# A change to a kernel

A Trainium2 kernel in raw Bass. Each change is traced through the code before it is run; then its result is given, and at the end why.

## The inputs

From the reference program:

~~~python
kernel_name = 'mk_decoder_preln_d1_seqx_r8_65db7a'
~~~

The reference program's inputs, by name, type and shape:

~~~text
x: float32 [16, 64, 512]
ctx_4096: float32 [16, 64, 512]
L0_attn_w_q: float32 [512, 4096]
L0_attn_w_k: float32 [512, 1024]
L0_attn_w_v: float32 [512, 1024]
L0_attn_w_o: float32 [4096, 512]
L0_attn_w_lq: float32 [512, 128]
L0_attn_w_lk: float32 [128, 4096]
L0_attn_w_lv: float32 [512, 4096]
L0_attn_w_lo: float32 [4096, 512]
L0_xattn_Wq: float32 [512, 64]
L0_xattn_Wk: float32 [512, 64]
L0_xattn_Wv: float32 [512, 64]
L0_xattn_Wo: float32 [64, 512]
L0_xattn_bo: float32 [64]
L0_xattn_g: float32 [1, 64, 1]
L0_ffn_w_gate: float32 [1376, 512]
L0_ffn_w_up: float32 [1376, 512]
L0_ffn_w_down: float32 [512, 1376]
L0_ffn_ri_in: int32 [512]
L0_ffn_ri_mid: int32 [1376]
~~~

## The kernel

This version passes the check below. Parts that the changes do not touch are left out, as marked.

~~~python
from contextlib import ExitStack
import numpy as np
import concourse.bass as bass
from concourse import mybir
P = 128
BATCH, SEQ, DM = 16, 64, 512
TOK = BATCH * SEQ
NT = TOK // P
KT = DM // P
HEADS, KVH, HD = 32, 8, 128
GROUP = HEADS // KVH
HB = 2 * GROUP
# ... lines 13 to 25 left out
def shape_constants():
# ... lines 27 to 34 left out
    c[64:128, C_SIN:C_SIN + SEQ] = -sin / WS
    q = np.arange(P) % SEQ
    c[:, C_MASK:C_MASK + SEQ] = np.where(np.arange(SEQ)[None, :] <= q[:, None], 0.0, -1e30)
    p = np.arange(P)
    c[:, C_ONES:C_ONES + 32] = (p[:, None] // 64 == np.arange(32)[None, :] % 2)
# ... lines 40 to 45 stand in the diff
    def link(self, instruction):
        self.mark(instruction)
        self.wait()
    def mark(self, instruction):
        self.n += 1
        instruction.then_inc(self.sem, 1)
    def wait(self):
        self.engine.wait_ge(self.sem, self.base + self.n)
    def enter(self, start, it, per_body):
        self.base, self.n = it * per_body + start, 0
def layernorm_stats(dve, chain, nc, X, st, mv, rs):
    for t in range(NT):
        chain.link(nc.vector.bn_stats(st[:, t, :], X[:, t, :]))
    for t in range(NT):
        chain.mark(nc.vector.bn_aggr(mv[:, t, :], st[:, t, :]))
    chain.wait()
    return nc.vector.tensor_scalar(rs[:, :], mv[:, :, 1], EPS, None, ALU.add)
def attention_phase(nc, X, const, const_in, x_in, w_q, w_k, w_v, w_o, w_lq, w_lk, w_lv, w_lo, sem):
    with ExitStack() as ctx:
        def sb(name, shape, dt=F32):
            return ctx.enter_context(nc.sbuf_tensor(name, shape, dt))
        def ps(name, shape, dt=F32):
            return ctx.enter_context(nc.psum_tensor(name, shape, dt))
# ... lines 69 to 76 left out
        mv = sb("mv", [P, NT, 2])
        rs = sb("rs", [P, NT])
# ... lines 79 to 90 left out
        qT = sb("qT", [P, 2, TOK])
# ... lines 92 to 100 left out
        xn = s_sb[:, :, :].rearrange("p a b -> p (a b)").rearrange("p (a b) -> p a b", a=2)
# ... lines 102 to 105 left out
        S = ps("S", [P, 2 * NT, SEQ])
        TB = [ps(f"TB{i}", [P, 4, P]) for i in range(2)]
        OB = [ps(f"OB{i}", [P, HALF]) for i in range(2)]
        x_loaded, const_loaded, wlq_loaded = sem("x_loaded"), sem("const_loaded"), sem("wlq_loaded")
        w_loaded = [sem("w_loaded0"), sem("w_loaded1")]
        kv_loaded, o_loaded = sem("kv_loaded"), sem("o_loaded")
        dve_own, pool_own, act_own = sem("dve_own"), sem("pool_own"), sem("act_own")
        var_ready, root_ready, xn_ready = sem("var_ready"), sem("root_ready"), sem("xn_ready")
        xt_psum, xt_hi, xt_lo = sem("xt_psum"), sem("xt_hi"), sem("xt_lo")
        wlq_hi, wlq_lo, lq_psum, lq_hi, lq_lo = (sem(n) for n in ("wlq_hi", "wlq_lo", "lq_psum", "lq_hi", "lq_lo"))
        wt_hi, wt_lo, kv_hi, kv_lo, o_hi, o_lo = (sem(n) for n in ("wt_hi", "wt_lo", "kv_hi", "kv_lo", "o_hi", "o_lo"))
        pj_full, pj_free = sem("pj_full"), sem("pj_free")
        q_evac, lk_evac, k_evac = sem("q_evac"), sem("lk_evac"), sem("k_evac")
        q_roped, lk_roped, k_roped = sem("q_roped"), sem("lk_roped"), sem("k_roped")
        s_full, shifted, exp_done, pbd_ready = sem("s_full"), sem("shifted"), sem("exp_done"), sem("pbd_ready")
        t_full, t_free = sem("t_full"), sem("t_free")
        b_full, b_free, a_hi = sem("b_full"), sem("b_free"), sem("a_hi")
        pbd_zeroed = sem("pbd_zeroed")
# ... lines 124 to 137 left out
        def _(sp):
            def load_head(par, n):
                sp.dma_start(w_raw[:, par, 0:KT, :], wq_v[:, :, bass.ts(n, P)]).then_inc(w_loaded[par], 16)
                sp.dma_start(w_raw[:, par, KT, :], w_lk[:, bass.ts(n, P)]).then_inc(w_loaded[par], 16)
                sp.dma_start(w_raw[:, par, KT + 1:NW, :], wlv_v[:, :, bass.ts(n, P)]).then_inc(w_loaded[par], 16)
            def load_kv(g):
                sp.dma_start(kv_raw[:, 0:KT, :], wk_v[:, :, bass.ts(g, P)]).then_inc(kv_loaded, 16)
                sp.dma_start(kv_raw[:, KT:, :], wv_v[:, :, bass.ts(g, P)]).then_inc(kv_loaded, 16)
            def load_o(g, part):
                src = (wo_v, wlo_v)[part]
                sp.dma_start(o_raw[:, :, :], src[:, bass.ts(g, GROUP), :]).then_inc(o_loaded, 16)
            sp.dma_start(X[:, :, :], x_in.rearrange("(t p) n -> p t n", p=P)).then_inc(x_loaded, 16)
            sp.dma_start(wlq_raw[:, :, :], w_lq.rearrange("(k p) n -> p k n", p=P)).then_inc(wlq_loaded, 16)
# ... lines 151 to 154 left out
            def body(it, last):
                for h in range(HB):
                    if not (last and h >= HB - 2):
                        sp.wait_ge(wt_hi, it * HB + h + 1)
                        sp.wait_ge(wt_lo, it * HB + h + 1)
                        load_head(h % 2, it * HB + h + 2)
                    g = h // 4
                    if h % 4 == 0 and not (last and g == 1):
                        sp.wait_ge(kv_hi, it * 2 + g + 1)
                        sp.wait_ge(kv_lo, it * 2 + g + 1)
                        load_kv(it * 2 + g + 1)
                    if h % 4 == 1 or (h % 4 == 2 and not (last and g == 1)):
                        sp.wait_ge(o_hi, it * 4 + 2 * g + h % 4)
                        sp.wait_ge(o_lo, it * 4 + 2 * g + h % 4)
                        load_o(it * 2 + g + h % 4 - 1, h % 4 % 2)
# ... lines 170 to 173 left out
        def _(act):
# ... lines 175 to 181 left out
            act.sem_inc(t_free, 2)
# ... lines 183 to 188 left out
            act.wait_ge(var_ready, 1)
            nc.scalar.activation(rs[:, :], rs[:, :], ACT.Sqrt).then_inc(root_ready, 1)
            for t in range(NT):
                act.wait_ge(xt_psum, t + 1)
                hi_of(XT[:, 0, :, t * P:(t + 1) * P], TB[t % 2][:, :, :], 1.0).then_inc(xt_hi, 1)
# ... lines 194 to 218 left out
            def body(it, last):
                for h in range(HB):
                    n = it * HB + h
                    more = not (last and h == HB - 1)
                    base = it * PJ_BODY + PJ_PRO
                    k = pj_base(h)
                    if more and h % 4 == 3:
                        kv_steps(base, k, (h // 4 + 1) % 2, it * 2 + h // 4 + 1)
                        k += 4
                    if more:
                        act.wait_ge(q_roped, n + 1)
                        take(base, k, q_raw[:, 0:HALF], 1.0)
                    act.wait_ge(shifted, n + 1)
                    nc.scalar.activation(s_sb[:, :, :], s_sb[:, :, :], ACT.Exp, scale=SCALE).then_inc(exp_done, 1)
                    if more:
                        take(base, k + 1, q_raw[:, HALF:], 1.0)
                        act.wait_ge(lk_roped, n + 1)
                        take(base, k + 2, lk_raw[:, 0:HALF], 1.0)
                        take(base, k + 3, lk_raw[:, HALF:], 1.0)
                        take(base, k + 4, lv[:, (h + 1) % 2, 0:4, :], 1 / WS)
                    if not (last and h >= HB - 2):
                        act.wait_ge(w_loaded[h % 2], (it * (HB // 2) + h // 2 + 2) * 48)
                        hi_of(w16[:, h % 2, 0], w_raw[:, h % 2]).then_inc(wt_hi, 1)
                    if h % 4 == 1:
                        g = h // 4
                        if not (last and g == 1):
                            act.wait_ge(kv_loaded, (it * 2 + g + 2) * 32)
                            hi_of(kv16[:, 0], kv_raw[:, :]).then_inc(kv_hi, 1)
                    if h % 4 in (1, 2):
                        part = h % 4 - 1
                        act.wait_ge(o_loaded, (it * 4 + 2 * (h // 4) + part + 1) * 16)
                        hi_of(o16[:, 0, part * GROUP:(part + 1) * GROUP], o_raw[:, :]).then_inc(o_hi, 1)
                    for j in range(4):
                        act.wait_ge(t_full, it * T_BODY + 4 * h + j + 1)
                        nc.scalar.activation(pT[:, 4 * j:4 * j + 4, :], TB[j % 2][:, :, :], ACT.Copy)\
                            .then_inc(t_free, 1)
                    for j in range(4):
                        if j == 2 and more:
                            take(base, k + 5, lv[:, (h + 1) % 2, 4:8, :], 1 / WS)
                        act.wait_ge(b_full, it * B_BODY + b_base(h) + j + 1)
                        kt = (h % 4) + GROUP * (j // 2)
                        hi_of(aT[:, 0, kt, (j % 2) * HALF:(j % 2 + 1) * HALF], OB[j % 2][:, :], 1.0)\
                            .then_inc(a_hi, 1)
# ... lines 262 to 265 left out
        def _(pool):
# ... lines 267 to 278 left out
            def body(it, last):
                own.enter(3, it, 3 * HB)
                for h in range(HB):
                    if last and h == HB - 1:
                        break
                    k = pj_base(h) + (4 if h % 4 == 3 else 0) + 4
                    pool.wait_ge(pj_free, it * PJ_BODY + PJ_PRO + 2 + k)
                    pool.wait_ge(lk_roped, it * HB + h + 1)
                    pool.wait_ge(s_full, it * HB + h + 1)
                    rope(lkT[:, (h + 1) % 2, :], lk_raw[:, :], lk_roped)
# ... lines 289 to 292 left out
        def _(dve):
# ... lines 294 to 343 left out
            def body(it, last):
                own.enter(PRO, it, D_BODY)
                for h in range(HB):
                    n = it * HB + h
                    more = not (last and h == HB - 1)
# ... lines 349 to 394 left out
                    if h % 4 == 3:
                        for t in range(NT):
                            dve.wait_ge(b_full, it * B_BODY + b_base(h) + 4 + t + 1)
                            nc.vector.scalar_tensor_tensor(X[:, t, :], OB[t % 2][:, :], 1 / WS, X[:, t, :],
                                                           ALU.mult, ALU.add).then_inc(b_free, 1)
# ... lines 400 to 407 left out
        def _(pe):
# ... lines 409 to 423 left out
            for t in range(NT):
                pe.wait_ge(xn_ready, t + 1)
# ... lines 426 to 467 left out
            def body(it, last):
                for h in range(HB):
# ... lines 470 to 472 left out
                    more = not (last and h == HB - 1)
# ... lines 474 to 494 left out
                    for j in range(4):
                        pe.wait_ge(t_free, it * T_BODY + 4 * h + j + 1)
# ... lines 497 to 499 left out
                    for j in range(4):
# ... lines 501 to 503 left out
                        if j < 2:
                            pe.wait_ge(t_free, it * T_BODY + 4 * h + 2 * j + 2 + 2)
# ... lines 506 to 518 left out
            with pe.Fori(0, ITERS - 1) as it:
                body(it, False)
            body(ITERS - 1, True)
def cross_phase(nc, X, const, const_in, ctx_in, ctxT_in, WqT, WkT, Wv, WoT, bo, gain, sem):
    with ExitStack() as stack:
        def sb(name, shape, dt=F32):
            return stack.enter_context(nc.sbuf_tensor(name, shape, dt))
        def ps(name, shape, dt=F32):
            return stack.enter_context(nc.psum_tensor(name, shape, dt))
        CH = SEQ
        XH, XD = 8, 64
        HID = XH * XD
        JT = HID // P
        NN = DM // P
        ident = const[:, C_ID:C_ID + P]
        const_x = sb("x_const", [P, C_END - C_ONES])
        ones2 = const_x[:, 0:32]
        pick2 = const_x[:, 32:32 + P]
# ... lines 537 to 543 stand in the diff
        w_raw = sb("x_wraw", [P, 2, HID])
        w16 = sb("x_w16", [P, 2, 2, HID], F16)
        wv_sb = sb("x_wv", [64, XH, CH])
        wo_sb = sb("x_wo", [64, XH, CH])
        U = sb("x_U_sb", [64, HID])
        bo_sb = sb("x_bias", [P, 1])
        g_raw = sb("x_graw", [P, 1])
        g8 = sb("x_g8", [P, 1])
        ct = sb("x_ct", [P, 2, NN, CH])
        kmax = sb("x_kmax", [P, 2, JT])
        knmax = sb("x_knmax", [P, 2, JT])
        ksum = sb("x_ksum", [P, 2, JT])
        krec = sb("x_krec", [P, JT])
        ek = sb("x_ek", [P, 2, JT, DM])
        eT = sb("x_eT", [P, NN, HID])
        qmax = sb("x_qmax", [P, NN, XH])
        qsum = sb("x_qsum", [P, 2, NN, XH])
        qs = sb("x_qs", [P, 2, NN, HID])
        qT = sb("x_qT", [P, JT, DM])
# ... lines 563 to 569 stand in the diff
        QB = [ps(f"x_QB{i}", [P, DM]) for i in range(2)]
# ... lines 571 to 581 stand in the diff
        def _(sp):
            sp.dma_start(w_raw[0:64, 0, :], WqT).then_inc(s["wqk_loaded"], 16)
# ... lines 584 to 590 stand in the diff
                sp.dma_start(bo_sb[64 * r:64 * r + 64, :], bo.rearrange("(c o) -> c o", o=1)).then_inc(s["small_loaded"], 16)
                sp.dma_start(g_raw[64 * r:64 * r + 64, :], gain.rearrange("a c o -> (a c) o")).then_inc(s["small_loaded"], 16)
            sp.dma_start(const_x[:, :], const_in[:, C_ONES:C_END]).then_inc(s["const2"], 16)
            def load_ct(par, b):
                src = ctxT_in[bass.ds(b, 1), :, :].rearrange("o (k p) c -> p (o k) c", p=P)
                sp.dma_start(ct[:, par], src).then_inc(ct_loaded[par], 16)
            load_ct(0, 0)
            load_ct(1, 1)
            with sp.Fori(0, NT - 1) as it:
                for par in range(2):
                    sp.wait_ge(s["g_full"], it * 2 + par + 1)
                    load_ct(par, it * 2 + par + 2)
        @block.scalar
        def _(act):
            def copy(dst, src, scale=1.0):
                return nc.scalar.activation(dst, src, ACT.Copy, scale=scale)
            act.sem_inc(s["k_free"], 2)
# ... lines 608 to 626 stand in the diff
                                     bias=knmax[:, par, j:j + 1],
                                     accum_out=ksum[:, par, j:j + 1]).then_inc(s["k_free"], 1)
            def q_exp(n, par, half):
                act.wait_ge(s["q_free"], n * NN + 2 * half + 2 + 2)
# ... lines 631 to 636 stand in the diff
            for j in range(JT):
# ... lines 638 to 656 stand in the diff
                        transposed(n, 4 + k, qT[:, k, :].rearrange("p (a b) -> p a b", b=P))
                    if more:
                        q_exp(n + 1, 1 - par, 1)
# ... lines 660 to 673 stand in the diff
                pool.wait_ge(s["qrec_ready"], n * 2 + half + 1)
                c = slice(2 * half, 2 * half + 2)
# ... lines 676 to 683 stand in the diff
                        norm(it * 2 + par + 1, 1 - par, 0)
                        norm(it * 2 + par + 1, 1 - par, 1)
            with pool.Fori(0, NT - 1) as it:
                body(it, False)
            body(NT - 1, True)
        @block.vector
        def _(dve):
            own = Chain(dve, s["own"])
            dve.sem_inc(s["q_free"], 2)
            dve.sem_inc(s["y_free"], 1)
            dve.sem_inc(s["mt_ready"], 1)
            dve.sem_inc(s["bc_free"], 2)
            ins = layernorm_stats(dve, own, nc, X, st, mv, rs)
            ins.then_inc(s["var_ready"], 1)
# ... lines 698 to 724 stand in the diff
                nc.vector.tensor_scalar(knmax[:, par, j:j + 1], kmax[:, par, j:j + 1], -1 / WS, None,
                                        ALU.mult).then_inc(s["kneg_ready"], 1)
            def q_shift(n, par, i):
                dve.wait_ge(s["q_full"], n * NN + i + 1)
                v3 = QB[i % 2][:, :].rearrange("p (h d) -> p h d", d=XD)
                own.link(nc.vector.tensor_reduce(qmax[:, i, :], v3, AX.X, ALU.max))
                nc.vector.tensor_tensor(qs[:, par, i, :].rearrange("p (h d) -> p h d", d=XD), v3,
                                        qmax[:, i, :].unsqueeze(2).to_broadcast([P, XH, XD]),
                                        ALU.subtract).then_inc(s["q_free"], 1)
            def q_sum(n, par, half):
                dve.wait_ge(s["q_exp"], n * 2 + half + 1)
                c = slice(2 * half, 2 * half + 2)
                v3 = qs[:, par, c, :].rearrange("p a (h d) -> p (a h) d", d=XD)
                r2 = qsum[:, par, c, :].rearrange("p a h -> p (a h)")
                own.link(nc.vector.tensor_reduce(r2, v3, AX.X, ALU.add))
                nc.vector.reciprocal(r2, r2).then_inc(s["qrec_ready"], 1)
            for j in range(JT):
                k_max(0, 0, j)
            for i in range(NN):
                q_shift(0, 0, i)
                if i % 2:
# ... lines 746 to 752 stand in the diff
                    more = not (last and par == 1)
                    if more:
                        k_max(n + 1, 1 - par, 0)
# ... lines 756 to 766 stand in the diff
                    dve.wait_ge(s["m_full"], n + 1)
                    for r in range(2):
                        c = slice(64 * r, 64 * r + 64)
                        ins = nc.vector.tensor_tensor(
                            MT[c, :, :], GB[c, :].rearrange("p (j a o) -> p j a o", a=2, o=CH)[:, :, r, :],
                            krec[c, :].unsqueeze(2).to_broadcast([64, JT, CH]), ALU.mult)
# ... lines 773 to 793 stand in the diff
                own.mark(nc.vector.tensor_tensor(X[:, t, :], X[:, t, :], scaled[:, t % 2, :], ALU.add))
            own.wait()
        @block.tensor
        def _(pe):
            pe.wait_ge(s["wvo_loaded"], 32)
            for h in range(XH):
                ins = nc.tensor.matmul(GB[0:64, h * CH:(h + 1) * CH], wv_sb[:, h, :], wo_sb[:, h, :],
# ... lines 801 to 809 stand in the diff
                    ins = nc.tensor.matmul(KB[j % 2][:, :], w16[:, 1, a, j * P:(j + 1) * P], mov,
# ... lines 811 to 816 stand in the diff
                    ins = nc.tensor.matmul(QB[i % 2][:, :], stat, w16[:, 0, a, :], start=(a == 0), stop=(a == 1))
                ins.then_inc(s["q_full"], 1)
            def k_transposes(n, par, k):
                pe.wait_ge(s["t_free"], n * 8 + k + 1)
                for j in range(JT):
                    ins = nc.tensor.transpose(TB[k % 2][:, j, :], ek[:, par, j, k * P:(k + 1) * P], ident)
                ins.then_inc(s["t_full"], 1)
            def q_transposes(n, par, k):
                pe.wait_ge(s["t_free"], n * 8 + 4 + k + 1)
                for i in range(NN):
                    ins = nc.tensor.transpose(TB[k % 2][:, i, :], qs[:, par, i, k * P:(k + 1) * P], ident)
# ... lines 828 to 837 stand in the diff
                    if more:
                        k_proj(n + 1, 0)
# ... lines 840 to 845 stand in the diff
                    if more:
                        k_proj(n + 1, 2)
# ... lines 848 to 853 stand in the diff
                    for k in range(NN):
                        ins = nc.tensor.matmul(GB[0:64, :], ct[:, par, k, :], eT[:, k, :],
                                               start=(k == 0), stop=(k == NN - 1))
                    ins.then_inc(s["g_full"], 1)
                    pe.wait_ge(s["q_normed"], n * 2 + 2)
                    q_transposes(n, par, 0)
                    q_transposes(n, par, 1)
                    pe.wait_ge(s["gt_ready"], n + 1)
                    for j in range(JT):
                        ins = nc.tensor.matmul(GB[:, j * P:(j + 1) * P], GT[:, j * P:(j + 1) * P],
                                               U[:, j * P:(j + 1) * P], start=True, stop=True)
# ... lines 865 to 895 stand in the diff
SPLIT = 128
FP8_MAX = 448.0
GSCALE = 448.0 * 6.0
TINY = 1e-8
# ... lines 900 to 902 left out
RMAX = bass.bass_isa.ReduceOp.max
# ... lines 904 to 909 left out
def weight_phase(nc, const, w16, wd16, wT, wdT, scratch, ri_in_cols, ri_mid_cols, ri_mid_last, sem):
    with ExitStack() as stack:
        def sb(name, shape, dt=F32):
            return stack.enter_context(nc.sbuf_tensor(name, shape, dt))
        def ps(name, shape, dt=F32):
            return stack.enter_context(nc.psum_tensor(name, shape, dt))
# ... lines 916 to 930 left out
        AB = [ps(f"p_AB{i}", [P, DM]) for i in range(4)]
        BB = [ps(f"p_BB{i}", [P, 2, KT, P], F16) for i in range(4)]
        idx_loaded, g_in, g_down = sem("p_idx_loaded"), [sem("p_g_in0"), sem("p_g_in1")], sem("p_g_down")
        stored = [[sem(f"p_stored{m}{r}") for r in range(4)] for m in range(2)]
        g_mid = [sem("p_g_mid0"), sem("p_g_mid1")]
        a_full, a_read, rounded, q_ready, own_sem = (sem("p_a_full"), sem("p_a_read"), sem("p_rounded"),
                                                     sem("p_q_ready"), sem("p_own"))
        hi_ready, lo_ready, id_ready = sem("p_hi_ready"), sem("p_lo_ready"), sem("p_id_ready")
        b_full, b_act, b_dve = sem("p_b_full"), sem("p_b_act"), sem("p_b_dve")
# ... lines 940 to 967 left out
        def _(pool):
# ... lines 969 to 972 left out
            for m in range(2):
                for k in range(KT):
                    pool.indirect_dma_start(
                        out=gathered[:, m, k * FF:(k + 1) * FF], out_offset=None, in_=wT[m][:, :],
                        in_offset=bass.IndirectOffsetOnAxis(ap=idx_in[:, k:k + 1], axis=0)).then_inc(g_in[m], 16)
            for i in range(FT):
                n = rows_of(i)
                pool.indirect_dma_start(
                    out=down[0:n, i, :], out_offset=None, in_=wdT[:, :],
                    in_offset=bass.IndirectOffsetOnAxis(ap=idx_mid[0:n, i:i + 1], axis=0)).then_inc(g_down, 16)
            def gather_halves(m, i):
# ... lines 984 to 988 left out
                pool.indirect_dma_start(
                    out=halves[m][0:n, i].rearrange("p a k -> p (a k)"), out_offset=None, in_=scratch[m][:, :],
                    in_offset=bass.IndirectOffsetOnAxis(ap=idx_mid[0:n, i:i + 1], axis=0)).then_inc(g_mid[m], 16)
            for j in range(NQ):
                n, w, dst = shape_of(j)
                pool.wait_ge(hi_ready, j + 1)
                nc.gpsimd.tensor_tensor(dst[1], quant[0:n, j % RING, 0:w], dst[0], ALU.subtract).then_inc(lo_ready, 1)
# ... lines 996 to 1001 left out
        def _(sp):
            for j, (m, i) in enumerate(ROWS):
                n = rows_of(i)
                sp.wait_ge(lo_ready, j + 1)
# ... lines 1006 to 1053 left out
        def _(act):
# ... lines 1055 to 1062 left out
            def back(b):
                if b % 2 == 0:
                    bank, dst = back_banks(b)
# ... lines 1066 to 1080 left out
        def _(dve):
            own = Chain(dve, own_sem)
            def ratios(j):
                n, w, dst = shape_of(j)
                nb = w // QB16
                bank = blocks(AB[j % 4][0:n, 0:w])
# ... lines 1087 to 1103 left out
            def back(b):
                if b % 2:
                    bank, dst = back_banks(b)
# ... lines 1107 to 1126 left out
def feed_forward_phase(nc, X, const, const_in, w16, wd16, ri_in, out, sem):
    with ExitStack() as stack:
        def sb(name, shape, dt=F32):
            return stack.enter_context(nc.sbuf_tensor(name, shape, dt))
        def ps(name, shape, dt=F32):
            return stack.enter_context(nc.psum_tensor(name, shape, dt))
# ... lines 1133 to 1141 left out
        mv = sb("f_mv", [P, NT, 2])
        rs = sb("f_rs", [P, NT])
# ... lines 1144 to 1147 left out
        xn = sb("f_xn", [P, 2, DM])
# ... lines 1149 to 1176 left out
        TB = [ps(f"f_TB{i}", [P, 4, P]) for i in range(3)]
        GA = [ps(f"f_GA{i}", [P, DM]) for i in range(2)]
        UA = [ps(f"f_UA{i}", [P, DM]) for i in range(2)]
        YB = ps("f_YB", [P, DM])
# ... lines 1181 to 1195 left out
        def _(pool):
# ... lines 1197 to 1205 left out
            def body(t, last):
                if not last:
                    over_scale(t + 1)
                pool.wait_ge(s["m_ready"], t + 1)
                h = row(H[:, bass.ds(t, 1), 0:WP])
                own.link(nc.gpsimd.tensor_tensor(h, h, mm[:, 0:WP], ALU.add))
                own.link(nc.gpsimd.tensor_tensor(h, h, mm[:, 0:WP], ALU.subtract))
                if t >= 1:
                    pool.wait_ge(s["ht_full"], t * 3)
                hb = H[:, bass.ds(t, 1), 0:WP].rearrange("p o (b e) -> p (o b) e", e=QB16)
                nc.gpsimd.tensor_tensor(blocks(hq[:, 0:WP]), hb,
                                        spread(row(hs[:, 2, bass.ds(t, 1), 0:WP // QB16]), P, WP // QB16),
                                        ALU.mult).then_inc(s["hp_ready"], 1)
# ... lines 1219 to 1223 left out
        def _(act):
            def copy(dst, src, scale=1.0):
                return nc.scalar.activation(dst, src, ACT.Copy, scale=scale)
# ... lines 1227 to 1237 left out
            def body(t, last):
                for c in range(NC):
                    if c == NC - 1 and not last:
                        high(t + 1)
                    act.wait_ge(s["gu_full"], t * NC + c + 1)
                    nc.scalar.activation(th[:, c % 2, :], GA[c % 2][:, 0:CW], ACT.Tanh, scale=0.5 / WS)\
                        .then_inc(s["th_ready"], 1)
# ... lines 1245 to 1255 left out
        def _(dve):
# ... lines 1257 to 1319 left out
            def hidden(t, c):
# ... lines 1321 to 1326 left out
                if c % 2:
# ... lines 1328 to 1330 left out
                    nc.vector.tensor_reduce(row(hmax[:, bass.ds(t, 1), (c - 1) * CW // QB16:(c + 1) * CW // QB16]),
                                            hb, AX.X, ALU.max, apply_absolute_value=True).then_inc(s["max_ready"], 1)
            def body(t, last):
                own.enter(PRO, t, BODY)
                if not last:
                    token_ratios(t + 1)
                hidden(t, 0)
                if not last:
                    token_rounding()
                hidden(t, 1)
                if not last:
                    token_products(t + 1)
                hidden(t, 2)
                if not last:
                    a_lo(t + 1)
                hidden(t, 3)
                assert last or own.n == BODY, (own.n, BODY)
# ... lines 1348 to 1365 left out
            def x_add(t):
                dve.wait_ge(s["y_full"], t + 1)
# ... lines 1368 to 1377 left out
            def quantise(t, before):
# ... lines 1379 to 1404 left out
                nc.vector.scalar_tensor_tensor(hq[:, FF - SPLIT:], res[:, :], gm[:, 1:2], hq[:, FF - SPLIT:],
                                               ALU.mult, ALU.add).then_inc(s["hq_ready"], 1)
# ... lines 1407 to 1415 left out
        def _(pe):
            PASSES = ((0, 0), (0, 1), (1, 0))
            for t in range(NT):
                pe.wait_ge(s["xn_ready"], t + 1)
# ... lines 1420 to 1459 left out
            def transpose_hidden(t):
                pe.wait_ge(s["hq_ready"], t + 1)
                pe.wait_ge(s["hp_ready"], t + 1)
                for c in range(3):
                    for i in range(4 * c, min(4 * c + 4, FT)):
                        n = rows_of(i)
                        ins = nc.tensor.transpose(TB[c][0:n, i - 4 * c, :], hq[:, i * P:i * P + n], ident)
                    ins.then_inc(s["ht_full"], 1)
            def down_product(t, first):
                pe.wait_ge(s["ht_lo"], t * 3 + 3)
                if not first:
                    pe.wait_ge(s["y_read"], t)
                for i in range(FT):
                    n = rows_of(i)
                    for q, (a, b) in enumerate(PASSES):
                        ins = nc.tensor.matmul(YB[:, :], hT[0:n, a, i, :], wd16[0:n, b, i, :],
                                               start=(i == 0 and q == 0), stop=(i == FT - 1 and q == 2))
                ins.then_inc(s["y_full"], 1)
            transpose_hidden(0)
            down_product(0, True)
            transpose_hidden(1)
            with pe.Fori(2, NT) as t:
# ... lines 1482 to 1489 stand in the diff
    with ExitStack() as ctx:
        def sem(name):
            return ctx.enter_context(nc.semaphore(name))
        X = ctx.enter_context(nc.sbuf_tensor("X", [P, NT, DM], F32))
        const = ctx.enter_context(nc.sbuf_tensor("const", [P, C_COMMON], F32))
        attention_phase(nc, X, const, const_in, x_in, w_q, w_k, w_v, w_o, w_lq, w_lk, w_lv, w_lo, sem)
        cross_phase(nc, X, const, const_in, ctx_in, ctxT_in, x_WqT, x_WkT, x_Wv, x_WoT, x_bo, x_g, sem)
        w16 = ctx.enter_context(nc.sbuf_tensor("w16_ffn", [P, 2, 2, KT, FF], F16))
        wd16 = ctx.enter_context(nc.sbuf_tensor("wd16_ffn", [P, 2, FT, DM], F16))
        weight_phase(nc, const, w16, wd16, (w_gateT, w_upT), w_downT, scratch, ri_in_cols, ri_mid_cols, ri_mid_last, sem)
        feed_forward_phase(nc, X, const, const_in, w16, wd16, ri_in, out, sem)
# ... lines 1501 to 1530 left out
~~~

## The check

Each version is built for the chip and then run in the instruction-level simulator with its race detector on. The run must end, and the outputs must be finite and agree with the reference within bounds. A version can fail by a data race, a semaphore race, a deadlock, NaN or inf, wrong values, a read of memory that it has not written, or a refusal by the build. The simulator fills memory that was never written with NaN and refuses most reads of bytes that still belong to an earlier tile.

## Change 1, to the kernel above

~~~diff
--- before.py
+++ after.py
@@ -40,6 +40,8 @@
     c[:, C_PICK:C_PICK + P] = (p[:, None] % 32 == p[None, :] // 64)
     c[:, C_IOTA:C_IOTA + KT] = p[:, None] + P * np.arange(KT)[None, :]
     return c
+def row(ap):
+    return ap.rearrange("p o n -> p (o n)")
 class Chain:
     def __init__(self, engine, sem):
         self.engine, self.sem, self.base, self.n = engine, sem, 0, 0
@@ -537,7 +539,7 @@
         st = sb("x_st", [P, NT, 6])
         mv = sb("x_mv", [P, NT, 2])
         rs = sb("x_rs", [P, NT])
-        xn = sb("x_xn", [P, 2, DM])
+        xn = sb("x_xn", [P, DM])
         ctx_raw = sb("x_ctx", [P, NT, DM])
         XS = sb("x_XS", [P, BATCH, DM], F16)
         CS = sb("x_CS", [P, BATCH, DM], F16)
@@ -563,7 +565,7 @@
         GT = sb("x_GT", [64, HID])
         MT = sb("x_MT", [P, JT, CH])
         y = sb("x_y", [P, NT, DM])
-        sq = sb("x_sq", [P, 2, DM])
+        sq = sb("x_sq", [P, NT, DM])
         root = sb("x_root", [P, 2, DM])
         scaled = sb("x_scaled", [P, 2, DM])
         KB = [ps(f"x_KB{i}", [P, DM]) for i in range(2)]
@@ -571,11 +573,12 @@
         TB = [ps(f"x_TB{i}", [P, 4, P]) for i in range(2)]
         GB = ps("x_GB", [P, DM])
         YB = ps("x_YB", [P, DM])
-        names = ("ctx_loaded wqk_loaded wvo_loaded small_loaded own var_ready root_ready xn_ready xs_hi xs_lo cs_hi cs_lo "
+        names = ("wqk_loaded wvo_loaded small_loaded own var_ready root_ready xn_ready xs_hi xs_lo cs_hi cs_lo "
                  "wqk_hi wqk_lo u_full u_ready k_full k_free kneg_ready ek_ready q_full q_free q_exp "
                  "qrec_ready q_normed t_full t_free g_full gt_ready m_full mt_ready y_full y_free sq_ready "
                  "ss_full rec_ready bc_full bc_free ssroot_ready const2").split()
         s = {n: sem("x_" + n) for n in names}
+        ctx_loaded = [sem(f"x_ctx_loaded{t}") for t in range(NT)]
         ct_loaded = [sem("x_ct_loaded0"), sem("x_ct_loaded1")]
         block = stack.enter_context(nc.Block())
         @block.sync
@@ -584,7 +587,8 @@
             sp.dma_start(w_raw[64:128, 0, :], WqT).then_inc(s["wqk_loaded"], 16)
             sp.dma_start(w_raw[0:64, 1, :], WkT).then_inc(s["wqk_loaded"], 16)
             sp.dma_start(w_raw[64:128, 1, :], WkT).then_inc(s["wqk_loaded"], 16)
-            sp.dma_start(ctx_raw[:, :, :], ctx_in.rearrange("(t p) n -> p t n", p=P)).then_inc(s["ctx_loaded"], 16)
+            for t in range(NT):
+                sp.dma_start(ctx_raw[:, t, :], ctx_in[t * P:(t + 1) * P, :]).then_inc(ctx_loaded[t], 16)
             sp.dma_start(wv_sb[:, :, :], Wv.rearrange("(h e) c -> e h c", e=XD)).then_inc(s["wvo_loaded"], 16)
             sp.dma_start(wo_sb[:, :, :], WoT.rearrange("(h e) c -> e h c", e=XD)).then_inc(s["wvo_loaded"], 16)
             for r in range(2):
@@ -608,19 +612,23 @@
             act.sem_inc(s["t_free"], 2)
             act.wait_ge(s["wqk_loaded"], 64)
             copy(w16[:, :, 0, :], w_raw[:, :, :], WS).then_inc(s["wqk_hi"], 1)
-            act.wait_ge(s["ctx_loaded"], 16)
-            for r in range(2):
+            def context_high(n):
+                t, r = divmod(n, 2)
                 c = slice(64 * r, 64 * r + 64)
-                copy(CS[c, r:BATCH:2, :], ctx_raw[c, :, :]).then_inc(s["cs_hi"], 1)
+                act.wait_ge(ctx_loaded[t], 16)
+                copy(CS[c, n, :], ctx_raw[c, t, :]).then_inc(s["cs_hi"], 1)
+            context_high(0)
+            context_high(1)
             act.wait_ge(s["u_full"], 1)
             copy(U[:, :], GB[0:64, :]).then_inc(s["u_ready"], 1)
             act.wait_ge(s["var_ready"], 1)
             nc.scalar.activation(rs[:, :], rs[:, :], ACT.Sqrt).then_inc(s["root_ready"], 1)
-            for t in range(NT):
+            def x_high(t):
                 act.wait_ge(s["xn_ready"], t + 1)
                 for r in range(2):
                     c = slice(64 * r, 64 * r + 64)
-                    copy(XS[c, 2 * t + r, :], xn[c, t % 2, :]).then_inc(s["xs_hi"], 1)
+                    copy(row(XS[c, bass.ds(2 * t + r, 1), :]), xn[c, :]).then_inc(s["xs_hi"], 1)
+            x_high(0)
             def k_exp(n, par, j):
                 act.wait_ge(s["kneg_ready"], n * JT + j + 1)
                 nc.scalar.activation(ek[:, par, j, :], KB[j % 2][:, :], ACT.Exp, scale=1 / WS,
@@ -631,6 +639,12 @@
                 c = slice(2 * half, 2 * half + 2)
                 nc.scalar.activation(qs[:, par, c, :], qs[:, par, c, :], ACT.Exp, scale=1 / WS)\
                     .then_inc(s["q_exp"], 1)
+            def square(t):
+                act.wait_ge(s["y_free"], t + 2)
+                nc.scalar.activation(sq[:, t, :], y[:, t, :], ACT.Square).then_inc(s["sq_ready"], 1)
+            def root_of(i):
+                act.wait_ge(s["ss_full"], 4 * i + 4)
+                nc.scalar.activation(root[:, i, :], (KB[0], QB[0])[i][:, :], ACT.Sqrt).then_inc(s["ssroot_ready"], 1)
             def transposed(n, k, dst):
                 act.wait_ge(s["t_full"], n * 8 + k + 1)
                 copy(dst, TB[k % 2][:, :, :]).then_inc(s["t_free"], 1)
@@ -638,19 +652,25 @@
                 k_exp(0, 0, j)
             for half in range(2):
                 q_exp(0, 0, half)
+            for n in range(2, BATCH):
+                context_high(n)
             def body(it, last):
                 for par in range(2):
                     n = it * 2 + par
                     more = not (last and par == 1)
-                    if more:
-                        k_exp(n + 1, 1 - par, 0)
-                        k_exp(n + 1, 1 - par, 1)
                     for k in range(4):
                         transposed(n, k, eT[:, k, :].rearrange("p (a b) -> p a b", b=P))
+                        if more and k % 2:
+                            k_exp(n + 1, 1 - par, k // 2)
                     if more:
                         q_exp(n + 1, 1 - par, 0)
+                        if par == 0 and not last:
+                            x_high(it + 1)
                         k_exp(n + 1, 1 - par, 2)
                         k_exp(n + 1, 1 - par, 3)
+                    else:
+                        for t in range(NT - 1):
+                            square(t)
                     act.wait_ge(s["g_full"], n + 1)
                     copy(GT[:, :], GB[0:64, :]).then_inc(s["gt_ready"], 1)
                     for k in range(4):
@@ -660,14 +680,9 @@
             with act.Fori(0, NT - 1) as it:
                 body(it, False)
             body(NT - 1, True)
-            for t in range(NT):
-                act.wait_ge(s["y_free"], NT + 1)
-                if t >= 2:
-                    act.wait_ge(s["ss_full"], t - 1)
-                nc.scalar.activation(sq[:, t % 2, :], y[:, t, :], ACT.Square).then_inc(s["sq_ready"], 1)
-            act.wait_ge(s["ss_full"], NT)
-            for i, bank in enumerate((KB[0], QB[0])):
-                nc.scalar.activation(root[:, i, :], bank[:, :], ACT.Sqrt).then_inc(s["ssroot_ready"], 1)
+            root_of(0)
+            square(NT - 1)
+            root_of(1)
         @block.gpsimd
         def _(pool):
             def norm(n, par, half):
@@ -676,8 +691,17 @@
                 v3 = qs[:, par, c, :].rearrange("p a (h d) -> p (a h) d", d=XD)
                 r3 = qsum[:, par, c, :].rearrange("p a h -> p (a h)").unsqueeze(2).to_broadcast([P, 2 * XH, XD])
                 nc.gpsimd.tensor_tensor(v3, v3, r3, ALU.mult).then_inc(s["q_normed"], 1)
+            def context_low(n):
+                t, r = divmod(n, 2)
+                a, b = slice(64 * r, 64 * r + 64), slice(64 - 64 * r, 128 - 64 * r)
+                pool.wait_ge(s["cs_hi"], n + 1)
+                nc.gpsimd.tensor_tensor(CS[b, n, :], ctx_raw[a, t, :], CS[a, n, :], ALU.subtract).then_inc(s["cs_lo"], 1)
+            context_low(0)
+            context_low(1)
             norm(0, 0, 0)
             norm(0, 0, 1)
+            for n in range(2, BATCH):
+                context_low(n)
             def body(it, last):
                 for par in range(2):
                     if not (last and par == 1):
@@ -698,27 +722,26 @@
             dve.wait_ge(s["wqk_hi"], 1)
             nc.vector.scalar_tensor_tensor(w16[:, :, 1, :], w_raw[:, :, :], WS, w16[:, :, 0, :],
                                            ALU.mult, ALU.subtract).then_inc(s["wqk_lo"], 1)
-            for r in range(2):
-                a, b = slice(64 * r, 64 * r + 64), slice(64 - 64 * r, 128 - 64 * r)
-                dve.wait_ge(s["cs_hi"], r + 1)
-                nc.vector.tensor_tensor(CS[b, r:BATCH:2, :], ctx_raw[a, :, :], CS[a, r:BATCH:2, :],
-                                        ALU.subtract).then_inc(s["cs_lo"], 1)
             dve.wait_ge(s["small_loaded"], 64)
             own.link(nc.vector.tensor_scalar(g8[:, :], g_raw[:, :], float(np.sqrt(CH)), None, ALU.mult))
             dve.wait_ge(s["root_ready"], 1)
             own.link(nc.vector.reciprocal(rs[:, :], rs[:, :]))
-            for t in range(NT):
-                if t >= 2:
-                    dve.wait_ge(s["xs_lo"], 2 * (t - 1))
-                    dve.wait_ge(s["xs_hi"], 2 * (t - 1))
-                nc.vector.tensor_scalar(xn[:, t % 2, :], X[:, t, :], mv[:, t, 0:1], rs[:, t:t + 1],
+            def normed(t):
+                if not (type(t) is int and t == 0):
+                    dve.wait_ge(s["xs_lo"], 2 * t)
+                    dve.wait_ge(s["xs_hi"], 2 * t)
+                mean = mv[:, bass.ds(t, 1), 0:1].rearrange("p o n -> p (o n)")
+                nc.vector.tensor_scalar(xn[:, :], row(X[:, bass.ds(t, 1), :]), mean, rs[:, bass.ds(t, 1)],
                                         ALU.subtract, ALU.mult).then_inc(s["xn_ready"], 1)
+            def x_low(t):
                 dve.wait_ge(s["xn_ready"], t + 1)
                 for r in range(2):
                     a, b = slice(64 * r, 64 * r + 64), slice(64 - 64 * r, 128 - 64 * r)
                     dve.wait_ge(s["xs_hi"], 2 * t + r + 1)
-                    nc.vector.tensor_tensor(XS[b, 2 * t + r, :], xn[a, t % 2, :], XS[a, 2 * t + r, :],
-                                            ALU.subtract).then_inc(s["xs_lo"], 1)
+                    nc.vector.tensor_tensor(row(XS[b, bass.ds(2 * t + r, 1), :]), xn[a, :],
+                                            row(XS[a, bass.ds(2 * t + r, 1), :]), ALU.subtract).then_inc(s["xs_lo"], 1)
+            normed(0)
+            x_low(0)
             def k_max(n, par, j):
                 dve.wait_ge(s["k_full"], n * JT + j + 1)
                 own.link(nc.vector.tensor_reduce(kmax[:, par, j:j + 1], KB[j % 2][:, :], AX.X, ALU.max))
@@ -746,7 +769,11 @@
                     q_sum(0, 0, i // 2)
             PRO = own.n
             BODY = 2 * (JT + NN + 2) + 2 * 2
-            def body(it, last):
+            def read_y(it):
+                dve.wait_ge(s["y_full"], it + 1)
+                nc.vector.tensor_scalar(row(y[:, bass.ds(it, 1), :]), YB[:, :], bo_sb[:, :], None, ALU.add)\
+                    .then_inc(s["y_free"], 1)
+            def body(it, first, last):
                 own.enter(PRO, it, BODY)
                 for par in range(2):
                     n = it * 2 + par
@@ -756,11 +783,18 @@
                         k_max(n + 1, 1 - par, 1)
                         q_shift(n + 1, 1 - par, 0)
                         q_shift(n + 1, 1 - par, 1)
+                    if par == 0 and not first:
+                        read_y(it - 1)
+                    if par == 0 and not last:
+                        normed(it + 1)
+                    if more:
                         k_max(n + 1, 1 - par, 2)
                         k_max(n + 1, 1 - par, 3)
                         q_sum(n + 1, 1 - par, 0)
                         q_shift(n + 1, 1 - par, 2)
                         q_shift(n + 1, 1 - par, 3)
+                    if par == 0 and not last:
+                        x_low(it + 1)
                     dve.wait_ge(s["k_free"], n * JT + JT + 2)
                     own.link(nc.vector.reciprocal(krec[:, :], ksum[:, par, :]))
                     own.link(nc.vector.tensor_scalar(krec[:, :], krec[:, :], XD ** -0.5, None, ALU.mult))
@@ -773,21 +807,23 @@
                     ins.then_inc(s["mt_ready"], 1)
                     if more:
                         q_sum(n + 1, 1 - par, 1)
-                dve.wait_ge(s["y_full"], it + 1)
-                yt = y[:, bass.ds(it, 1), :].rearrange("p o n -> p (o n)")
-                nc.vector.tensor_scalar(yt, YB[:, :], bo_sb[:, :], None, ALU.add).then_inc(s["y_free"], 1)
                 if not last:
                     assert own.n == BODY, (own.n, BODY)
-            with dve.Fori(0, NT - 1) as it:
-                body(it, False)
-            body(NT - 1, True)
-            for i in range(2):
+            body(0, True, False)
+            with dve.Fori(1, NT - 1) as it:
+                body(it, False, False)
+            body(NT - 1, False, True)
+            read_y(NT - 1)
+            def inverse_norm(i):
                 dve.wait_ge(s["ssroot_ready"], i + 1)
                 own.link(nc.vector.tensor_scalar(root[:, i, :], root[:, i, :], 1e-12, None, ALU.max))
                 nc.vector.reciprocal(root[:, i, :], root[:, i, :]).then_inc(s["rec_ready"], 1)
+            inverse_norm(0)
             for t in range(NT):
+                if t == 2:
+                    inverse_norm(1)
                 dve.wait_ge(s["bc_full"], t + 1)
-                ins = nc.vector.scalar_tensor_tensor(scaled[:, t % 2, :], y[:, t, :], g8[:, :], TB_flat(TB[t % 2]),
+                ins = nc.vector.scalar_tensor_tensor(scaled[:, t % 2, :], y[:, t, :], g8[:, :], (KB[1], QB[1])[t % 2][:, :],
                                                      ALU.mult, ALU.mult)
                 ins.then_inc(s["bc_free"], 1)
                 dve.wait_ge(s["bc_free"], t + 3)
@@ -801,9 +837,10 @@
                                        start=True, stop=True)
             ins.then_inc(s["u_full"], 1)
             pe.wait_ge(s["wqk_lo"], 1)
-            pe.wait_ge(s["cs_lo"], 2)
             pe.wait_ge(s["u_ready"], 1)
             def k_proj(n, j):
+                if j == 0:
+                    pe.wait_ge(s["cs_lo"], n + 1)
                 pe.wait_ge(s["k_free"], n * JT + j + 1)
                 mov = CS[:, bass.ds(n, 1), :].rearrange("p o n -> p (o n)")
                 for a in range(2):
@@ -811,6 +848,8 @@
                                            start=(a == 0), stop=(a == 1))
                 ins.then_inc(s["k_full"], 1)
             def q_proj(n, i):
+                if i == 0:
+                    pe.wait_ge(s["xs_lo"], n + 1)
                 pe.wait_ge(s["q_free"], n * NN + i + 1)
                 stat = XS[:, bass.ds(n, 1), i * P:(i + 1) * P].rearrange("p o n -> p (o n)")
                 for a in range(2):
@@ -828,10 +867,30 @@
                 ins.then_inc(s["t_full"], 1)
             for j in range(JT):
                 k_proj(0, j)
-            pe.wait_ge(s["xs_lo"], 2 * NT)
             for i in range(NN):
                 q_proj(0, i)
-            def body(it, last):
+            def out_proj(n, par, it):
+                pe.wait_ge(s["mt_ready"], n + 2)
+                pe.wait_ge(s["t_free"], n * 8 + 8 + 2)
+                if par == 0:
+                    pe.wait_ge(s["y_free"], it + 1)
+                for j in range(JT):
+                    ins = nc.tensor.matmul(YB[64 * par:64 * par + 64, :], MT[:, j, :], qT[:, j, :],
+                                           start=(j == 0), stop=(j == JT - 1))
+                if par == 1:
+                    ins.then_inc(s["y_full"], 1)
+            def squares(t):
+                pe.wait_ge(s["sq_ready"], t + 1)
+                r = 32 * (t % 4)
+                nc.tensor.matmul((KB[0], QB[0])[t // 4][r:r + 32, :], ones2, sq[:, t, :],
+                                 start=True, stop=True).then_inc(s["ss_full"], 1)
+            def broadcast(t):
+                pe.wait_ge(s["rec_ready"], t // 4 + 1)
+                pe.wait_ge(s["bc_free"], t + 1)
+                r = 32 * (t % 4)
+                nc.tensor.matmul((KB[1], QB[1])[t % 2][:, :], pick2[r:r + 32, :], root[r:r + 32, t // 4, :],
+                                 start=True, stop=True).then_inc(s["bc_full"], 1)
+            def body(it, first, last):
                 for par in range(2):
                     n = it * 2 + par
                     more = not (last and par == 1)
@@ -840,6 +899,10 @@
                         k_proj(n + 1, 1)
                         q_proj(n + 1, 0)
                         q_proj(n + 1, 1)
+                    if par == 1:
+                        out_proj(n - 1, 0, it)
+                    elif not first:
+                        out_proj(n - 1, 1, it - 1)
                     pe.wait_ge(s["k_free"], n * JT + JT + 2)
                     for k in range(NN):
                         k_transposes(n, par, k)
@@ -848,6 +911,12 @@
                         k_proj(n + 1, 3)
                         q_proj(n + 1, 2)
                         q_proj(n + 1, 3)
+                    else:
+                        pe.wait_ge(s["const2"], 16)
+                        pe.wait_ge(s["k_free"], BATCH * JT + 2)
+                        pe.wait_ge(s["q_free"], BATCH * NN + 2)
+                        for t in range(NT - 1):
+                            squares(t)
                     pe.wait_ge(s["t_free"], n * 8 + 4 + 2)
                     pe.wait_ge(ct_loaded[par], (it + 1) * 16)
                     pe.wait_ge(s["mt_ready"], n + 1)
@@ -865,31 +934,16 @@
                     ins.then_inc(s["m_full"], 1)
                     q_transposes(n, par, 2)
                     q_transposes(n, par, 3)
-                    pe.wait_ge(s["mt_ready"], n + 2)
-                    pe.wait_ge(s["t_free"], n * 8 + 8 + 2)
-                    if par == 0:
-                        pe.wait_ge(s["y_free"], it + 1)
-                    for j in range(JT):
-                        ins = nc.tensor.matmul(YB[64 * par:64 * par + 64, :], MT[:, j, :], qT[:, j, :],
-                                               start=(j == 0), stop=(j == JT - 1))
-                ins.then_inc(s["y_full"], 1)
-            with pe.Fori(0, NT - 1) as it:
-                body(it, False)
-            body(NT - 1, True)
-            pe.wait_ge(s["const2"], 16)
-            for t in range(NT):
-                pe.wait_ge(s["sq_ready"], t + 1)
-                r = 32 * (t % 4)
-                nc.tensor.matmul((KB[0], QB[0])[t // 4][r:r + 32, :], ones2, sq[:, t % 2, :],
-                                 start=True, stop=True).then_inc(s["ss_full"], 1)
-            for t in range(NT):
-                pe.wait_ge(s["rec_ready"], t // 4 + 1)
-                pe.wait_ge(s["bc_free"], t + 1)
-                r = 32 * (t % 4)
-                nc.tensor.matmul(TB_flat(TB[t % 2]), pick2[r:r + 32, :], root[r:r + 32, t // 4, :],
-                                 start=True, stop=True).then_inc(s["bc_full"], 1)
-def TB_flat(t):
-    return t[:, :, :].rearrange("p a b -> p (a b)")
+            body(0, True, False)
+            with pe.Fori(1, NT - 1) as it:
+                body(it, False, False)
+            body(NT - 1, False, True)
+            out_proj(BATCH - 1, 1, NT - 1)
+            for t in range(4):
+                broadcast(t)
+            squares(NT - 1)
+            for t in range(4, NT):
+                broadcast(t)
 FF = 1376
 FT = -(-FF // P)
 QB16 = 16
@@ -1482,8 +1536,6 @@
                 down_product(t - 1, False)
                 transpose_hidden(t)
             down_product(NT - 1, False)
-def row(ap):
-    return ap.rearrange("p o n -> p (o n)")
 def decoder_layer(nc, const_in, x_in, ctx_in, ctxT_in, w_q, w_k, w_v, w_o, w_lq, w_lk, w_lv, w_lo,
                   x_WqT, x_WkT, x_Wv, x_WoT, x_bo, x_g, w_gateT, w_upT, w_downT, ri_in, ri_in_cols, ri_mid_cols, ri_mid_last, out):
     scratch = [nc.dram_tensor(f"scratch{m}", (FF, 2 * DM), F16, kind="Internal").ap() for m in range(2)]
~~~

### Trace

1. The hunks, in order.
- `row` moves up; unchanged.
- `xn` becomes one slot `[P, DM]`; `sq` grows to `[P, NT, DM]`.
- `ctx_loaded` becomes 8 semaphores, one DMA per `t`.
- ACT: `context_high(n)` per batch, `x_high(t)` moved into the loop, `square`, `root_of`, `k_exp` 0 and 1 moved between the `transposed` calls.
- POOL: new `context_low(n)` takes the `cs_lo` subtraction from DVE.
- DVE: `normed`, `x_low`, `read_y` in the loop, first trip peeled, `inverse_norm`, tail reads `KB[1]`/`QB[1]`.
- PE: `cs_lo`/`xs_lo` waits per batch, `out_proj` delayed one half-trip, `squares(0..6)` in the last half-trip, `broadcast` into `KB[1]`/`QB[1]`.

Constants: NT=8, BATCH=16, JT=NN=4.

2. Space. `sq` grows from 4 KiB to 16 KiB per partition, `xn` shrinks by 2 KiB: net 10 KiB. The phase holds X 16, const_x under 1, w_raw 4, w16 4, wv and wo 4, U 2, ct 2, ek 16, eT 8, qs 16, qT 8, ctx 16, XS 16, CS 16, GT 2, MT 1, y 16, sq 16, root 4, scaled 4, xn 2: about 175 KiB plus `const`, whose width is left out. That is well below 208 KiB. Seven more semaphores; the printed names total under the 256 on the core, of which some are reserved. PSUM stays at 8 banks.

3. Is `context_low` legal on GpSimd? All operands are SBUF; both inputs start on `a`, the output on `b`. The Trainium skill (GPSIMD Engine Reference) describes each core working on its own 16 partitions for ordinary compute and does not state a refusal for an output that starts elsewhere. A build refusal is possible and cannot be decided from the printed lines. Ordering: `cs_hi >= n+1` follows ACT's in-order increments, each after `ctx_loaded[t] >= 16`. Writes `CS[b, n]` are disjoint from ACT's `CS[a, n]`. `k_proj(n,0)` waits `cs_lo >= n+1`, which carries both halves.

4. Does `context_high(2..15)` close a cycle? ACT issues them after `q_exp(0,0,1)`, needing only DMAs. POOL runs `norm(0,0,*)` first, needing `qrec_ready` 1 and 2 from the DVE prologue, which needs `q_exp`. `k_proj(1,0)` needs `cs_lo >= 2`, given before. All satisfiable.

5. Single-slot `xn`. `normed(1)` waits `xs_lo >= 2`, `xs_hi >= 2`: both readers of t=0 are done. `x_high(1)` waits `xn_ready >= 2`; `x_low(1)` waits `xn_ready >= 2`, then `xs_hi >= 3, 4`. `q_proj(2,0)` waits `xs_lo >= 3`, `q_proj(3,0)` waits 4; `XS[:, 2]` needs high half (xs_hi 3) and low half (xs_lo 3), both covered. Cycle test at n=0: `x_low(1)` sits after `q_shift(1,·,3)` on DVE; `x_high(1)` sits after `q_exp(1,1,0)` on ACT and before `k_exp(1,·,2)`. `q_proj(1,2..3)` needs only `q_free`; `k_max(1,·,2)` needs `k_proj(1,2)`, which needs `k_free >= 7` from `k_exp(1,·,0)`, earlier on ACT. PE waits `xs_lo >= 3` only at n=1. No cycle; it=6 gives `xs_lo` 15, 16 for n=14, 15.

6. Moved `k_exp`. PE at n=0 waits `k_free >= 6`, reached in the prologue (2+4). ACT `transposed(0,0..1)` needs those transposes, then `k_exp(1,1,0)` needs `kneg_ready >= 5`, from `k_proj(1,0)` issued earlier. At n=1 PE waits `k_free >= 10`, from `k_exp(1,·,3)`, in ACT's n=0 half. It writes `ek[:, 1-par]`, last read by transposes of n-1, which ACT consumed through `t_full`. Closed.

7. Delayed `out_proj(n-1)`. It reads `MT` and `qT` of n-1 after `mt_ready >= n+1` and `t_free >= 8n+2`. Can `MT` or `qT` be overwritten first? DVE writes `MT` for n after `m_full >= n+1`, and ACT writes `qT` after `t_full` of n's q-transposes; both increments come from PE instructions later than `out_proj(n-1)`, and the Trainium skill (PSUM — Partial Sum Buffer) states matmuls complete in program order. `YB`: `out_proj(2,0,1)` waits `y_free >= 2`, from `read_y(0)` in DVE it=1 par 0, which waits `y_full >= 1` from `out_proj(1,1,0)` in PE it=1 par 0. Before `read_y(0)` DVE needs only `k_proj(3,0..1)` and `q_proj(3,0..1)`, issued ahead of it. Last: `out_proj(15,1,7)` gives `y_full` 8 for `read_y(7)`. `own.n` is unchanged, since the new helpers use no `own.link`.

8. `squares(0..6)` at n=15. They write `KB[0]` and `QB[0]` after `k_free >= 66` and `q_free >= 66`: all 64 readers done. `square(t)` waits `y_free >= t+2`; `read_y(6)` gives 8 in DVE it=7 par 0. ACT issues them after `transposed(15,0..3)`, and PE waits for them after `k_transposes(15)`. Consistent.

9. Tail PSUM banks. `root_of(0)` waits `ss_full >= 4` and reads all of `KB[0]`; later squares go to `QB[0]`, another bank. `root_of(1)` waits 8, after `squares(7)`, which needs `sq_ready` 8 from `square(7)`, after `y_free >= 9`. `broadcast` writes `KB[1]`/`QB[1]`, covered by the same 66 waits, and `bc_free >= t+1` guards reuse. No shared bank is left unordered.

10. Does the tail order close a cycle? PE order: `broadcast(0..3)`, `squares(7)`, `broadcast(4..7)`. DVE order: `read_y(7)`, `inverse_norm(0)`, t=0, t=1, `inverse_norm(1)`, t=2, ...
- `broadcast(0)`, `(1)`: `rec_ready >= 1`, `bc_free >= 1, 2` (starts at 2). Run; `bc_full` = 2.
- DVE t=0: `bc_free` 3; t=1: `bc_free` 4.
- `broadcast(2)` waits `rec_ready >= 2//4+1 = 1`, `bc_free >= 3`; `broadcast(3)` waits 1 and `bc_free >= 4`. Both are met by t=0 and t=1, which precede `inverse_norm(1)`.
- `squares(7)` then runs, `ss_full` = 8, `root_of(1)` gives `ssroot_ready` 2, `inverse_norm(1)` proceeds, `rec_ready` = 2.
- t=2 needs `bc_full >= 3`, present. `broadcast(4)` needs `rec_ready >= 2`, `bc_free >= 5`. 
The chain completes with no slack: `if t == 2` is the earliest safe position.

11. Remaining tail hazards. `scaled[:, t%2]` and the X add keep their waits (`bc_free >= t+3`). `y[:, t]` read by DVE after its own write: for t=7, `read_y(7)` is ordered through `y_free` 9, `sq_ready` 8, `ss_full` 8, `bc_full` 8. For t=0..3, `ssroot_ready >= 1` carries `ss_full` 4 and `y_free >= 5`. `rec_ready` increments come in DVE order. `mv`, `rs` register-offset scalars are float32 `[P,1]`, both at partition 0, with `rs` closed by `own.link`.

12. `x_low` has both SBUF inputs starting on `a`, so the quadrant hang rule of the Trainium skill (VectorE: DVE Perf Modes) is not met. `normed(t)` for t ≥ 1 reads `X` before any tail write, ordered by `xn_ready`.

13. Weighing. No cycle, unordered access or unwritten read follows from the printed lines. The riskiest new access is `context_low` on GpSimd writing `CS[b, n, :]` from partitions `a`; its ordering is closed by `pool.wait_ge(s["cs_hi"], n + 1)` and `pe.wait_ge(s["cs_lo"], n + 1)`, its legality is left open. Next are the register-offset `XS` accesses inside the loops. The forecast is a pass, with a build refusal as the main alternative.

Verdict before the run: it passes the check (chance of passing: 62 in 100).

### Result

The version failed with a data race.

~~~text
RaceCondition: Serialization hazard (Pool instruction with Q7 core 0 reading SBUF partitions 64-79 then Pool instruction with Q7 core 4 reading SBUF partitions 64-79): the earlier instruction is Pool instruction #136 and engine Pool is only synchronized with Pool instructions through #135 when the current instruction issues; two Q7 cores both reading, or both writing, the same 16 SBUF partitions at the same time can corrupt data and hang the Pool engine (seen on trn2 hardware). Make the Pool engine wait for the earlier instruction's completion before it issues the current one.
Earlier instruction:
I-7827 :  PL TensorTensor wait:S[x_cs_hi]>=2 out=[dt.float16@x_CS_set+512:[[8192, 64], [1, 512]]] in=[dt.float32@x_ctx_set+262144:[[4096, 64], [1, 512]], dt.float16@x_CS_set+524800:[[8192, 64], [1, 512]]] op=AluOpType.subtract  update:S[x_cs_lo]++1
Current instruction:
I-7829 :  PL TensorTensor wait:S[x_qrec_ready]>=1 out=[dt.float32@x_qs_set:[[4096, 128], [1, 1024]]] in=[dt.float32@x_qs_set:[[4096, 128], [1, 1024]], dt.float32@x_qsum_set:[[64, 128], [1, 16], [0, 64]]] op=AluOpType.mult  update:S[x_q_normed]++1
~~~

## Trying a fix

The earlier instruction (#136, `x_cs_hi>=2`) is `context_low(1)`: its inputs start at partition 64, so core 0 reads 64-79. The current one is `norm(0, 0, 0)` on all 128 partitions, where core 4 reads 64-79. Its wait, `qrec_ready >= 1`, reaches back through `k_proj(0, 0)` only to `cs_lo` 1, the increment of `context_low(0)`. Moving the subtraction to Pool set this off. The repair must make Pool wait for completion wherever the 64-partition and 128-partition forms meet. The slip recurs twice: `norm(0, 0, 1)` before `context_low(2)`, whose cores 0-3 write 64-127, and `context_low(15)` before the loop's norms. Successive `context_low` calls give each 16 partitions the same core, so waits at the three changeovers suffice.

~~~diff
--- before.py
+++ after.py
@@ -699,8 +699,11 @@
             context_low(0)
             context_low(1)
+            pool.wait_ge(s["cs_lo"], 2)
             norm(0, 0, 0)
             norm(0, 0, 1)
+            pool.wait_ge(s["q_normed"], 2)
             for n in range(2, BATCH):
                 context_low(n)
+            pool.wait_ge(s["cs_lo"], BATCH)
             def body(it, last):
                 for par in range(2):
~~~

`cs_lo` stands at 2, `q_normed` at 2 and `cs_lo` at `BATCH` = 16 exactly when all earlier Pool work of the other form is complete. Each wait counts increments of Pool instructions already issued, so no cycle arises, and later increments follow the wait. No space or semaphore is added. The remaining risk is a second fault, hidden so far, in the loop's register-offset accesses or the rearranged tail; the trace's orderings there hold on recount. Chance of passing: 84 in 100.

The patched version passed the check.

The run confirms that the three waits leave no hazard the race detector reports, and the check found no second fault in the loop or the tail; the patched version was not run on a chip. No run tested a wait alone, so the need for the second and third rests on the core count. The patch cures the fault and keeps the subtraction on Pool. It gives up overlap between Pool instructions at the three changeovers only.

## Why change 1 failed

The deciding rule comes from the message: two Q7 cores must not both read, or both write, the same 16 partitions at once. Here it fired on different tensors. The Trainium skill (GPSIMD Engine Reference) says consecutive Pool instructions are no barrier between cores. Before the change the subtraction ran on DVE, and back-to-back `norm` calls were partition-aligned. The message reports corruption and hangs on trn2 hardware; no chip run was made.

The trace in hindsight. Step 3 saw the partition shift but asked only "Is `context_low` legal on GpSimd?". It checked ordering only against ACT and PE. Step 4 noted "POOL runs `norm(0,0,*)` first" and tested it only for cycles. Neither step asked whether program order on Pool keeps neighbouring instructions apart, although the page cited in step 3 warns that it does not. Step 3's picture of each core working on its own 16 partitions is false if read as a fixed map: the cores are counted from the operand's start partition.

Step 13's "No cycle, unordered access or unwritten read follows" is false as to unordered access, and the two waits it names as closing the risk do not order `norm(0, 0, 0)` behind `context_low(1)`. The build refusal it kept as the alternative did not occur: the patched version has the same instruction. The counts in steps 2 and 5 to 10 recount correctly. Step 7's reason that "the new helpers use no `own.link`" is false for `inverse_norm`, which calls it; that helper runs only in the tail, so the conclusion that the loop's `own.n` is unchanged still holds.

To carry over. When a GpSimd instruction is added with an operand that starts on another partition than the operands of its Pool neighbours, list which Q7 core touches which 16 partitions in it and in those neighbours, counting from each operand's start partition. Check that an explicit drain, or a wait that carries the earlier instruction's completion, directly or through another engine, stands between them wherever two different cores both read, or both write, the same 16 partitions, even on different tensors, and wherever one core reads bytes that another wrote.
